# A change to a kernel

A Trainium2 kernel in raw Bass. Each change is traced through the code before it is run; then its result is given, and at the end why.

## The inputs

From the reference program:

~~~python
kernel_name = 'mk_hybrid_d2_jaxref_r8_92e97d'
~~~

The reference program's inputs, by name, type and shape:

~~~text
L0_attn_a_x_bld: float32 [2, 1024, 128]
L0_attn_a_Wq: float32 [128, 16, 64]
L0_attn_a_Wkv_down: float32 [128, 32]
L0_attn_a_Wk_up: float32 [32, 16, 64]
L0_attn_a_Wv_up: float32 [32, 16, 64]
L0_attn_a_Wout: float32 [16, 64, 128]
L0_attn_b_norm_w: float32 [128]
L0_attn_b_skip_w: float32 [256, 128]
L0_attn_b_in_w: float32 [256, 128]
L0_attn_b_conv_w: float32 [256, 4]
L0_attn_b_conv_b: float32 [256]
L0_attn_b_wd1: float32 [64, 256]
L0_attn_b_wd2: float32 [256, 64]
L0_attn_b_wd2_b: float32 [256]
L0_attn_b_wb: float32 [16, 256]
L0_attn_b_wc: float32 [16, 256]
L0_attn_b_A_log: float32 [256, 16]
L0_attn_b_W_D: float32 [256]
L0_attn_b_out_w: float32 [128, 256]
L0_ffn_W_fc: float32 [512, 128]
L0_ffn_W_proj: float32 [128, 512]
L1_attn_a_gamma: float32 [1, 1, 128]
L1_attn_a_beta: float32 [1, 1, 128]
L1_attn_a_w_qkv: float32 [128, 384]
L1_attn_a_w_out: float32 [128, 128]
L1_attn_a_b_out: float32 [128]
L1_attn_b_w_qkv: float32 [128, 384]
L1_attn_b_b_qkv: float32 [384]
L1_attn_b_w_proj: float32 [128, 128]
L1_attn_b_b_proj: float32 [128]
L1_ffn_Wg: float32 [8, 128, 512]
L1_ffn_Wu: float32 [8, 128, 512]
L1_ffn_Wd: float32 [8, 512, 128]
~~~

## The kernel

This version passes the check below. Parts that the changes do not touch are left out, as marked.

~~~python
from contextlib import ExitStack
import numpy as np
import concourse.bass as bass
from concourse import mybir
ALU = mybir.AluOpType
ACT = mybir.ActivationFunctionType
AX = mybir.AxisListType.X
F32 = mybir.dt.float32
F32R = mybir.dt.float32r
BF16 = mybir.dt.bfloat16
P = 128
B, L, D = 2, 1024, 128
T = B * L
NB = T // P
LB = L // P
EPS = 1e-5
MASKED = -3.0e38
AF_WORDS, AR_WORDS = 21 * 1024 - 640, 17664
def wait(eng, sem, n):
    if n > 0:
        eng.wait_ge(sem, n)
class Chain:
    def __init__(self, eng, sem):
        self.eng, self.sem, self.n = eng, sem, 0
# ... lines 25 to 33 left out
def f32(ap):
    return ap.bitcast(F32)
def build(nc, a, out, upto=8):
    ctx = ExitStack()
    with ctx:
        def sb(name, shape, dt=F32):
            return ctx.enter_context(nc.sbuf_tensor(name, shape, dt))
        def sem(name):
            return ctx.enter_context(nc.semaphore(name))
        ps = ctx.enter_context(nc.psum_tensor("ps", [P, 8, 512], F32))
        def bank(i, n=1):
            return ps[:, i:i + n, :].rearrange("p b c -> p (b c)")
        ident = sb("ident", [P, P])
# ... lines 47 to 61 left out
        hc = sb("hc", [P, 2, L])
        one6 = sb("one6", [P, 512 + P], F32R)
        negm6 = sb("negm6", [P, 4, 64], BF16)
        with nc.sbuf_tensor("AF_rounded", [P, AF_WORDS], F32R) as AF_R:
            with nc.sbuf_tensor("AR", [P, AR_WORDS], F32R) as AR:
# ... lines 67 to 108 left out
        def ln_dve(dve, link, s, per_batch=None):
# ... lines 110 to 224 left out
        def ln_tiles_norm_act(act, k, tiles):
            h = tiles[0] // HB
            act.wait_ge(ln_shift, k + 1)
            for t in tiles:
                act.activation(R[:, t, :], X[:, t, :], ACT.Identity, scale=rstd[:, t:t + 1],
                               bias=shift[:, t:t + 1]).then_inc(ln_norm, 1)
# ... lines 231 to 253 left out
        tf, tr = carver(AF, AF_WORDS), carver(AR, AR_WORDS)
# ... lines 255 to 547 left out
        def s0_act(act, link):
# ... lines 549 to 558 left out
            for r in range(2):
                act.activation(a32.rearrange("p (j r c) -> p j r c", r=2, c=LD)[:, :, r, :],
                               bank(5 + 2 * r)[:, 0:256].rearrange("p (j c) -> p j c", j=8), ACT.Copy,
                               scale=HD ** -0.5).then_inc(chain_act, 1)
# ... lines 563 to 657 left out
        def s0_dve(dve, link):
# ... lines 659 to 669 left out
            def item(x):
                i = AT[x]
                o = bank(i % 3)
                if x[0] == "q":
# ... lines 674 to 676 left out
                    dve.tensor_tensor(ql[:, k, :], o, f32(qh[:, k, :]), ALU.subtract).then_inc(s0_af, 1)
                elif x[0] == "n":
# ... lines 679 to 682 left out
                    dve.tensor_tensor(nl[0:16, u % 2, :], o[0:16, 0:P], f32(nh[0:16, u % 2, :]),
                                      ALU.subtract).then_inc(s0_af, 1)
                elif x[0] == "z":
                    u = x[1]
                    dve.wait_ge(s0_rz, u + 1)
                    dve.scalar_tensor_tensor(out=s0_t, in0=o, scalar=-1.0, in1=s0_r, op0=ALU.mult,
                                             op1=ALU.mult).then_inc(s0_af, 1)
# ... lines 690 to 692 left out
                    dve.scalar_tensor_tensor(out=s0_o, in0=s0_t, scalar=2.0, in1=bank(6 + u % 2), op0=ALU.add,
                                             op1=ALU.mult).then_inc(s0_oc, 1)
                elif x[0] == "y":
# ... lines 696 to 698 left out
                    dve.tensor_tensor(xb, xb, o[:, 0:256], ALU.add).then_inc(x_done, 1)
# ... lines 700 to 738 left out
        tf, tr = carver(AF, AF_WORDS), carver(AR, AR_WORDS)
# ... lines 740 to 742 left out
        for k in range(2):
# ... lines 744 to 746 left out
            tf, tr = carver(AF, AF_WORDS), carver(AR, AR_WORDS)
# ... lines 748 to 797 left out
        def fc_weights_dve(dve, k):
            dve.wait_ge(s1_fhi, k + 1)
            dve.tensor_tensor(FC[k]["lo"], bank(2), f32(FC[k]["hi"]), ALU.subtract).then_inc(s1_flo, 1)
# ... lines 801 to 824 left out
        def fc_squares(dve, k, i):
            for c in range(FF):
# ... lines 827 to 830 left out
                dve.scalar_tensor_tensor(out=FC[k]["h"][:, i % 2, c, :], in0=up_bank(n), scalar=0.0,
                                         in1=FC[k]["r"][:, n % 4, :], op0=ALU.max, op1=ALU.mult).then_inc(s1_h, 1)
        def fc_spikes(dve, link, k, i):
# ... lines 834 to 839 left out
            dve.scalar_tensor_tensor(out=c, in0=y, scalar=THR[-1], in1=c, op0=ALU.is_gt,
                                     op1=ALU.add).then_inc(s1_yc, 1)
            dve.wait_ge(s1_yc, n + 1)
            xs = X[:, 4 * i:4 * i + 4, :].rearrange("p t d -> p (t d)")
            dve.scalar_tensor_tensor(out=xs, in0=c, scalar=1.0 / len(THR), in1=xs, op0=ALU.mult,
                                     op1=ALU.add).then_inc(x_done, 1)
# ... lines 846 to 1020 left out
        tf, tr = carver(AF, AF_WORDS), carver(AR, AR_WORDS)
# ... lines 1022 to 1107 left out
        def moe_out_dve(dve, k, i, o):
            dve.wait_ge(m_tr, NT * k + i + 1)
            xs = X[:, 4 * i:4 * i + 4, :].rearrange("p t d -> p (t d)")
            dve.tensor_tensor(xs, xs, o, ALU.add).then_inc(x_done, 1)
# ... lines 1112 to 1167 left out
        def moe_split_dve(dve, k, l):
            n = LOAD0[k] + l
            dve.wait_ge(m_wh, n + 1)
            dve.tensor_tensor(low_of(n), raw_of(n), f32(high_of(n)), ALU.subtract).then_inc(m_wl, 1)
# ... lines 1172 to 1192 left out
        def moe_dve(dve, link, s):
            k = (s - 5) // 2
            def finish(n):
                m = PER * k + n
                dve.wait_ge(m_hh, m + 1)
                dve.tensor_tensor(MHL[k][m % 3], MH[k][m % 3], f32(MHH[k][m % 3]),
                                  ALU.subtract).then_inc(m_hl, 1)
            def total(q):
# ... lines 1201 to 1206 left out
                else:
                    dve.tensor_tensor(macc[:, i, :], macc[:, i, :], o, ALU.add).then_inc(m_acc, 1)
            for n in range(PER):
# ... lines 1210 to 1212 left out
                dve.tensor_tensor(MH[k][m % 3], bank(2 + m % 2), MSG[k][m % 3], ALU.mult).then_inc(m_h, 1)
# ... lines 1214 to 1218 left out
                    moe_split_dve(dve, k, SPLIT_AT[k][n - 1])
                if s == 5:
                    s4_end_dve(dve, link, n)
                    s6_ready_dve(dve, link, n)
                else:
                    s7_join_dve(dve, link, n)
            finish(PER - 1)
            total(NE * NT - 1)
            if s == 7:
                for i in (2, 3):
                    moe_out_dve(dve, k, i, bank(2 + i))
# ... lines 1230 to 1246 stand in the diff
        cb = tf(EC)
        db = tf(EC)
        wdd = tf(EC)
        raws = tf(5 * E2)
        wd1_raw = raws[:, 0:E2]
# ... lines 1252 to 1279 stand in the diff
        xc = [xc_a, by_c(XH_plain[:, :])]
# ... lines 1281 to 1287 stand in the diff
        s2_wc = sem("s2_wc")
        s2_wl = sem("s2_wl")
        s2_in = sem("s2_in")
        s2_ina = sem("s2_ina")
        s2_conv = sem("s2_conv")
# ... lines 1293 to 1299 stand in the diff
        s2_rl = sem("s2_rl")
        s2_zc = sem("s2_zc")
# ... lines 1302 to 1313 stand in the diff
        s2_hc = sem("s2_hc")
# ... lines 1315 to 1324 stand in the diff
            q.dma_start(sw_raw, a[pb + "skip_w"].rearrange("(c p) d -> p c d", p=P)).then_inc(s2_w, 16)
            q.dma_start(iw_raw, a[pb + "in_w"].rearrange("(c p) d -> p c d", p=P)).then_inc(s2_w, 16)
            q.dma_start(cw, a[pb + "conv_w"].rearrange("(c p) k -> p c k", p=P)).then_inc(s2_w, 16)
            for t, n in by_channel:
                q.dma_start(t.unsqueeze(2), a[pb + n].rearrange("(c p a) -> p c a", p=P, a=1),
                            allow_slow_non_contiguous=True).then_inc(s2_w, 16)
            q.dma_start(wd1_raw[0:DT], a[pb + "wd1"]).then_inc(s2_w, 16)
# ... lines 1332 to 1364 stand in the diff
            ln_half_rstd2(pool, link, s, 0)
            pool.wait_ge(s2_wc, 8)
            pool.memset(raws[:, 0:KW - 1], 0.0).then_inc(s2_sel, 1)
# ... lines 1368 to 1401 stand in the diff
            for c in range(EC):
                pe.transpose(bank(0)[:, P * c:P * c + P], iw_raw[:, c, :], ident[:, :])
# ... lines 1404 to 1412 stand in the diff
                pe.transpose(bank(1)[:, P * c:P * c + P], ow_raw[:, P * c:P * c + P], ident[:, :])
                pe.transpose(bank(1)[:, 256 + NS * c:256 + NS * c + NS], wb_raw[0:NS, P * c:P * c + P],
                             ident[0:NS, 0:NS])
                ins = pe.transpose(bank(1)[:, 320 + NS * c:320 + NS * c + NS], wc_raw[0:NS, P * c:P * c + P],
                                   ident[0:NS, 0:NS])
            ins.then_inc(s2_wT, 1)
        def in_bank(n):
            return bank((6, 7, 4, 5)[n % 4])
        def s2_pe(pe, s):
            pe.wait_ge(s1_h, 16)
            def project_in(n):
                kind, b, c, i = IN_SEQ[n]
                pe.wait_ge(ln_lo, 4 * s + 2 * b + i + 1)
                wait(pe, s2_ina, n - 3)
# ... lines 1427 to 1429 left out
                mm3(pe, in_bank(n), (w[0][:, P * c:P * c + P], w[1][:, P * c:P * c + P]),
                    xt(L * b + 512 * i, 512)).then_inc(s2_in, 1)
# ... lines 1432 to 1435 left out
                ln_quarter_pe(pe, s, i, bank(i - 2))
            for n in range(8, 16):
                project_in(n)
            def x_project(b):
                pe.wait_ge(s2_xc, 2 * b + 2)
                if b:
                    pe.wait_ge(s2_ina, 16)
                for i in range(2):
                    for c in range(EC):
                        ins = pe.matmul(bank((2, 4)[b] + i)[0:XB, :], wcat[:, c, :],
                                        xc[b][:, c, 512 * i:512 * i + 512], start=c == 0, stop=c == EC - 1)
# ... lines 1447 to 1498 stand in the diff
                for t in range(LB):
                    for c in range(EC):
# ... lines 1501 to 1516 stand in the diff
            act.activation(inT[0], bank(0)[:, 0:256], ACT.Copy).then_inc(s2_wc, 1)
            act.activation(skT[0], bank(0)[:, 256:512], ACT.Copy).then_inc(s2_wc, 1)
# ... lines 1519 to 1525 stand in the diff
            act.activation(owT, bank(1)[:, 0:256].rearrange("p (c d) -> p c d", c=EC), ACT.Copy).then_inc(s2_wc, 1)
            for lo, o in ((DT, 256), (DT + NS, 320)):
# ... lines 1528 to 1534 stand in the diff
                if kind == 0:
                    act.activation(xp[b][c][:, KW - 1 + 512 * i:KW - 1 + 512 * i + 512], in_bank(n),
                                   ACT.Copy).then_inc(s2_ina, 1)
                else:
                    act.activation(sk[b][:, c, 512 * i:512 * i + 512], in_bank(n), ACT.Silu).then_inc(s2_ina, 1)
            def silu(b):
                for c in range(EC):
                    act.wait_ge(s2_conv, 2 * b + c + 1)
                    act.activation(xc[b][:, c, :], uu[:, c, :], ACT.Silu, bias=cb[:, c:c + 1]).then_inc(s2_xc, 1)
            def take_x(b):
                for i in range(2):
                    act.wait_ge(s2_dr, 2 * b + i + 1)
                    act.activation(dtr[b][0:XB, 512 * i:512 * i + 512], bank((2, 4)[b] + i)[0:XB, :],
# ... lines 1548 to 1559 left out
            for n in range(4):
                c, i = n // 2, n % 2
                act.wait_ge(s2_z, n + 1)
                act.activation(sp_e[:, 1 - c, 512 * i:512 * i + 512], bank(Z_BANK[0][n]), ACT.Abs,
                               bias=db[:, c:c + 1]).then_inc(s2_ab, 1)
# ... lines 1565 to 1567 left out
            def soft(p, step):
                b, c = p // EC, p % EC
                e = sp_e[:, 1 - p % 2, :]
                if step == 0 and b:
                    wait(act, s2_add, p - 1)
                    link(act.activation(e, dl[b][:, c, :], ACT.Abs))
                    act.activation(dl[b][:, c, :], dl[b][:, c, :], ACT.Relu).then_inc(chain_act, 1)
                    link.n += 1
                if step == 1:
                    if b == 0:
                        act.wait_ge(s2_ab, 2 * c + 2)
                    link(act.activation(e, e, ACT.Exp, scale=-1.0))
# ... lines 1580 to 1620 stand in the diff
            dve.tensor_tensor(skT[1], bank(0)[:, 256:512], f32(skT[0]), ALU.subtract).then_inc(s2_wl, 1)
        def s2_dve(dve, link, s):
            def conv(b, c):
                dve.wait_ge(s2_ina, 8 * b + 2 * c + 2)
                if b:
                    dve.wait_ge(s2_xc, c + 1)
                x = xp[b][c]
                link(dve.tensor_scalar(uu[:, c, :], x[:, 0:L], cw[:, c, 0:1], None, ALU.mult))
                for k in range(1, KW):
                    ins = dve.scalar_tensor_tensor(out=uu[:, c, :], in0=x[:, k:k + L],
                                                   scalar=cw[:, c, k:k + 1], in1=uu[:, c, :],
                                                   op0=ALU.mult, op1=ALU.add)
                    if k < KW - 1:
                        link(ins)
# ... lines 1635 to 1641 stand in the diff
            conv(0, 1)
            for i in (2, 3):
                ln_gained_dve(dve, s, i)
            conv(1, 0)
            conv(1, 1)
            for n in range(4):
                c, i = n // 2, n % 2
# ... lines 1649 to 1671 stand in the diff
                xb = X[:, LB * b:LB * b + LB, :].rearrange("p t d -> p (t d)")
# ... lines 1673 to 1693 stand in the diff
        tf, tr = carver(AF, AF_WORDS), carver(AR, AR_WORDS)
        tf(16624)
        tr(16640)
        w4_raw = tf(3 * D)
        wo4_raw = tf(D)
        wq4T = tf(P)
        bout4 = tf(D)
        head_mask = tf(P)
        k4e = tf(L)
        k4t = tf(LB, P)
        v4 = tf(LB, P)
# ... lines 1705 to 1709 left out
        w4h, w4l = tr(3 * D), tr(3 * D)
        g4h, g4l = tr(P), tr(P)
# ... lines 1712 to 1730 left out
        def s4_weight_pe(pe):
            pe.wait_ge(s4_w, 48)
            pe.transpose(bank(0)[:, 0:P], w4_raw[:, 0:D], ident[:, :]).then_inc(s4_wt, 1)
# ... lines 1734 to 1738 left out
        def s4_weights_dve(dve):
            dve.wait_ge(s4_wh, 2)
            dve.tensor_tensor(w4l, w4_raw, f32(w4h), ALU.subtract).then_inc(s4_wl, 1)
        def s4_keys_pe(pe, b, first):
            pe.wait_ge(s4_wl, 1)
            pe.wait_ge(s1_h, 32)
            for i in range(2):
                pe.wait_ge(ln_lo, 4 * 4 + 2 * b + i + 1)
                ins = mm3(pe, bank(first + i), (w4h[:, D:2 * D], w4l[:, D:2 * D]), xt(L * b + 512 * i, 512))
# ... lines 1748 to 1751 left out
        def s4_exp_act(act, b, o):
            act.wait_ge(s4_m, b + 1)
            act.activation(k4e, o, ACT.Exp, bias=k4m[:, b:b + 1], accum_out=k4s[:, b:b + 1]).then_inc(s4_e, 1)
        def s4_values_pe(pe, b, first):
            if b:
                pe.wait_ge(s4_e, b + 1)
            for t in range(LB):
                ins = mm3(pe, bank(first + t // 4)[:, P * (t % 4):P * (t % 4) + P], xt(L * b + P * t, P),
# ... lines 1760 to 1767 left out
        def s4_transpose_pe(pe, b, first):
# ... lines 1769 to 1771 left out
            for t in range(LB):
                ins = pe.transpose(bank(first + t // 4)[:, P * (t % 4):P * (t % 4) + P], k4e[:, P * t:P * t + P],
                                   ident[:, :])
# ... lines 1775 to 1778 left out
        def s4_context_pe(pe, b, o):
# ... lines 1780 to 1782 left out
            for t in range(LB):
                ins = pe.matmul(o, v4[:, t, :], k4t[:, t, :], start=t == 0, stop=t == LB - 1)
            ins.then_inc(s4_c, 1)
        def s4_mask_dve(dve, b, o):
            dve.wait_ge(s4_c, 3 * b + 1)
            dve.wait_ge(s4_mask, H4)
            dve.tensor_tensor(ctxm, o, head_mask, ALU.mult).then_inc(s4_cm, 1)
# ... lines 1790 to 1792 left out
        def s4_scale_dve(dve, b, o):
            dve.wait_ge(s4_c, 3 * b + 2)
            dve.tensor_scalar(m2, o, k4r[:, b:b + 1], HD4 ** -0.5, ALU.mult, ALU.mult).then_inc(s4_cm, 1)
# ... lines 1796 to 1801 left out
        def s4_fold_dve(dve, b, o):
            dve.wait_ge(s4_cm, 4 * b + 3)
            dve.tensor_tensor(g4l, o, f32(g4h), ALU.subtract).then_inc(s4_cm, 1)
# ... lines 1805 to 1898 left out
        tf, tr = carver(AF, AF_WORDS), carver(AR, AR_WORDS)
        trf, tp = carver(AF_R, AF_WORDS), carver(AR_plain, AR_WORDS)
# ... lines 1901 to 1986 left out
        def make(pe, n, job, at):
            wait(pe, s6_st, n - 1 if at is None else n)
            if at is not None:
                pe.wait_ge(ln_lo, 4 * 6 + 2 + sum(1 for x in LN_AT if x < at))
                pe.wait_ge(x_done, X_AFTER[6] + at // LB)
# ... lines 1992 to 2014 left out
        def stack(dve, n, job, at):
# ... lines 2016 to 2020 left out
            elif job[0] == "k":
                _, b, x, i = job
                dve.scalar_tensor_tensor(out=k6[b][:, x, 512 * i:512 * i + 512],
                                         in0=f32(hi6_r[:, n % 2, :]), scalar=lo_k, in1=o,
                                         op0=ALU.mult, op1=ALU.add).then_inc(s6_st, 1)
            else:
                _, c, x = job
                wait(dve, s6_sc, 4 * (c - 1))
                dve.scalar_tensor_tensor(out=qs6[c % 2][:, x, :], in0=f32(hi6_r[:, n % 2, :]), scalar=lo_q, in1=o,
                                         op0=ALU.mult, op1=ALU.add).then_inc(s6_st, 1)
# ... lines 2031 to 2052 left out
        def scatter_part(act, link, g, i):
            if i == 0:
                act.wait_ge(s6_st, MADE[("q", g // 4, SS - 1)] + 1)
                act.wait_ge(s6_z, 6 if g < 2 else 7)
                wait(act, s6_s, 2 * LB * (g - 2))
# ... lines 2058 to 2108 left out
        def s6_ready_dve(dve, link, n):
            if 43 <= n < 43 + 2 * SS:
# ... lines 2111 to 2113 left out
                dve.tensor_tensor(rep_l[:, w, :].rearrange("p (i c d) -> p i c d", i=HS, c=4),
                                  src[:, w % SS].unsqueeze(2).to_broadcast([P, HS, 4, HD6]),
                                  f32(rep_h[:, w, :]).rearrange("p (i c d) -> p i c d", i=HS, c=4),
                                  ALU.subtract).then_inc(s6_wl, 1)
            if 51 <= n < 51 + 2 * SS:
# ... lines 2119 to 2121 left out
                dve.tensor_tensor(b6[32:33, P * w:P * w + P].rearrange("p (i c d) -> p i c d", i=HS, c=4),
                                  bsrc[:, w % SS].unsqueeze(2).to_broadcast([1, HS, 4, HD6]),
                                  f32(b6[0:1, P * w:P * w + P]).rearrange("p (i c d) -> p i c d", i=HS, c=4),
                                  ALU.subtract).then_inc(s6_wl, 1)
            if n == 59:
                dve.wait_ge(s6_wh, 4 * SS + 1)
                dve.tensor_tensor(bv6[32:33], b6_raw[0:1, 2 * D:3 * D], f32(bv6[0:1]), ALU.subtract).then_inc(s6_wl, 1)
            if n == 60:
                dve.wait_ge(s6_wh, 4 * SS + 2)
                dve.tensor_tensor(wv_l, w6_raw[:, 2 * D:3 * D], f32(wv_h), ALU.subtract).then_inc(s6_wl, 1)
            if n == 61:
# ... lines 2133 to 2136 left out
                for i, column in enumerate((lo_q, lo_k)):
                    dve.tensor_scalar(minus6[:, i, :], ident[:, :], column, None, ALU.mult).then_inc(s6_minus, 1)
# ... lines 2139 to 2171 left out
        def s6_pool(pool, link, s):
# ... lines 2173 to 2175 left out
            for m in range(NTI):
# ... lines 2177 to 2189 left out
                pool.tensor_tensor(p6[m % 3].rearrange("p (j q i) -> p j q i", j=HJ, i=2),
                                   e6[m % 4].rearrange("p (j q i) -> p j q i", j=HJ, i=2),
                                   w6i[:, m % 2, :].unsqueeze(1).unsqueeze(3).to_broadcast([P, HJ, P, 2]),
                                   ALU.mult).then_inc(s6_pp, 1)
        def project(pe, g):
            pe.wait_ge(s6_ot, g + 1)
            o = bank(6 + g % 2)[:, 0:P]
            for x in range(SS):
                pe.matmul(o, ot6[:, g % 2, P * x:P * x + P], wp6[:, x, :], start=x == 0, stop=False)
            pe.matmul(o, ones_row[0:1, :], bp6[0:1, :], start=False, stop=True).then_inc(s6_o, 1)
        def pv(pe, m, part):
# ... lines 2201 to 2214 left out
            if part == 1:
# ... lines 2216 to 2218 left out
                if m in LN_AT:
                    wait(pe, s6_st, jobs_before(m))
                    pe.wait_ge(ln_lo, 4 * 6 + 2 + sum(1 for at in LN_AT if at < m))
                    pe.wait_ge(x_done, X_AFTER[6] + m // LB)
# ... lines 2223 to 2265 left out
        def s6_pe(pe, s):
# ... lines 2267 to 2280 left out
            def subtract(j):
# ... lines 2282 to 2417 left out
        def _(pool):
            link = Chain(pool, chain_pool)
            link(pool.memset(ident[:, :], 0.0))
            link(pool.affine_select(out=ident[:, :], in_=ident[:, :], compare_op=ALU.not_equal, fill=1.0,
                                    base=0, pattern=[[-1, P]], channel_multiplier=1))
            link(pool.tensor_copy(ident_bf[:, :], ident[:, :]))
            link(pool.memset(causal_bf[:, :], 0.0))
            link(pool.affine_select(out=causal_bf[:, :], in_=causal_bf[:, :], compare_op=ALU.is_ge, fill=MASKED,
                                    base=0, pattern=[[-1, P]], channel_multiplier=1))
            link(pool.memset(causalT_bf, 0.0))
            link(pool.affine_select(out=causalT_bf, in_=causalT_bf, compare_op=ALU.is_ge, fill=MASKED,
                                    base=0, pattern=[[1, P]], channel_multiplier=-1))
# ... lines 2430 to 2485 left out
~~~

## The check

Each version is built for the chip and then run in the instruction-level simulator with its race detector on. The run must end, and the outputs must be finite and agree with the reference within bounds. A version can fail by a data race, a semaphore race, a deadlock, NaN or inf, wrong values, a read of memory that it has not written, or a refusal by the build. The simulator fills memory that was never written with NaN and refuses most reads of bytes that still belong to an earlier tile. The race detector takes semaphore waits and drains, with what follows from them, as order. Queue order serves between TensorE's matmuls and transposes, except in the row-tile case below; on another engine it does not order a compute instruction's write after an earlier compute instruction's read, whatever the distance. It also counts as data races, when nothing orders them, two engines on one PSUM bank and 32-partition quadrant, reads included; two matmuls from different row tiles of one tiling mode into one bank and quadrant; and two Pool instructions in which different Q7 cores both read or both write the same 16 partitions, the cores being counted from each operand's start partition. A wait on an engine's compute instruction covers its earlier compute instructions. Most reads of SBUF or PSUM bytes last written under another tensor's name are refused, padding included.

## Change 1, to the kernel above

~~~diff
--- before.py
+++ after.py
@@ -1230,17 +1230,16 @@
                 dve.wait_ge(x_done, X_AFTER[s + 1])
         E2, NS, DT, KW = 256, 16, 64, 4
         EC = E2 // P
-        EG = P // NS
-        NG = P // EG
         NP = B * EC
-        NU = NP * NG
+        NJ = B * NS
+        NU = EC * NJ
         XB = DT + 2 * NS
-        AR_USED = 4 * EC * P + NG * P + 4 * EC * L
+        AR_USED = 4 * EC * P + P * NS + 4 * EC * L
+        E_ACT = 6
         tf, tr = carver(AF, AF_WORDS), carver(AR, AR_USED)
         xp_a = tf(EC, L + 8)
         dl = [tf(EC, L), tf(EC, L)]
-        bbs = [tf(L), tf(L)]
-        ccs = [tf(L), tf(L)]
+        crow = [tf(L), tf(L), tf(L), tf(L)]
         sw_raw = tf(EC, D)
         iw_raw = tf(EC, D)
         cw = tf(EC, KW)
@@ -1252,28 +1251,31 @@
         wd2_raw = raws[:, E2:E2 + EC * DT].rearrange("p (c r) -> p c r", c=EC)
         wb_raw = raws[:, E2 + P:2 * E2 + P]
         wc_raw = raws[:, 2 * E2 + P:3 * E2 + P]
-        al_raw = raws[:, 3 * E2 + P:3 * E2 + 2 * P]
+        al_raw = raws[:, 3 * E2 + P:3 * E2 + P + EC * NS]
         ow_raw = raws[:, 4 * E2:5 * E2]
         wcat = tf(EC, XB)
         wd2T = tf(E2)
-        negA = tf(EC * NG)
+        negA = tf(EC * NS)
         owT = tf(EC, D)
-        gather = tf(4, 32)
+        bT = [tf(LB, NS), None]
         dA = tf(2, L)
         uu = tf(2, L)
         hs = tf(2, L)
         pre = tf(L + 8)
+        bT[1] = tf(LB, NS)
         inT = [tr(EC * P), tr(EC * P)]
         skT = [tr(EC * P), tr(EC * P)]
-        spread = tr(NG, P)
-        dlh, dll = tr(EC, L), tr(EC, L)
-        dxh, dxl = tr(EC, L), tr(EC, L)
         tp = carver(AR_plain, AR_WORDS)
-        tp(AR_USED)
+        tp(4 * EC * P)
+        dxT = [tp(LB, E2), tp(LB, E2)]
+        inputs = [tp(LB, E2), tp(LB, E2)]
+        dx = tp(EC, L)
         xc_a = tp(EC, L)
         sk_a = tp(EC, L)
         dtr_b = tp(L)
-        hcs = [hc[:, 0, :], hc[:, 1, :], dA[:, 0, :], dA[:, 1, :]]
+        hcs = [hc[:, 0, :], hc[:, 1, :], uu[:, 0, :], uu[:, 1, :]]
+        hss = [hs[:, 0, :], hs[:, 1, :], pre[:, 0:L]]
+        decays = [xp_a[:, 0, 0:L], xp_a[:, 1, 0:L], dA[:, 0, :]]
         def by_c(v):
             return v.rearrange("p (c l) -> p c l", c=EC)
         xp = [[xp_a[:, c, :] for c in range(EC)], [pre, raws[:, 0:L + 8]]]
@@ -1281,7 +1283,6 @@
         sk = [sk_a, by_c(XN[:, :, :].rearrange("p t d -> p (t d)"))]
         sp_e = by_c(XL_plain[:, :])
         dtr = [dA[:, 1, :], dtr_b]
-        dxp = [dA[:, 0, :]] + [pre[:, 0:L]] * (NP - 1)
         s2_w = sem("s2_w")
         s2_sel = sem("s2_sel")
         s2_wT = sem("s2_wT")
@@ -1293,7 +1294,6 @@
         s2_xc = sem("s2_xc")
         s2_dr = sem("s2_dr")
         s2_drc = sem("s2_drc")
-        s2_bd = sem("s2_bd")
         s2_cd = sem("s2_cd")
         s2_z = sem("s2_z")
         s2_ab = sem("s2_ab")
@@ -1302,12 +1302,13 @@
         s2_sp = sem("s2_sp")
         s2_add = sem("s2_add")
         s2_mul = sem("s2_mul")
-        s2_hid = sem("s2_hid")
-        s2_hix = sem("s2_hix")
-        s2_lod = sem("s2_lod")
-        s2_lox = sem("s2_lox")
-        s2_pd = sem("s2_pd")
-        s2_px = sem("s2_px")
+        s2_bt = sem("s2_bt")
+        s2_btc = sem("s2_btc")
+        s2_xt = sem("s2_xt")
+        s2_xtc = sem("s2_xtc")
+        s2_ua = sem("s2_ua")
+        s2_ud = sem("s2_ud")
+        s2_up = sem("s2_up")
         s2_dA = sem("s2_dA")
         s2_u = sem("s2_u")
         s2_h = sem("s2_h")
@@ -1315,10 +1316,12 @@
         s2_yg = sem("s2_yg")
         s2_y2 = sem("s2_y2")
         s2_o = sem("s2_o")
-        ORDER = [NG // 4 * j + r for r in range(NG // 4) for j in range(4)]
+        READY_AT = {9: (2, 0), 11: (2, 1), 15: (3, 0), 17: (3, 1)}
+        SOFT_AT = {2 + n: (2 + n // 3, n % 3) for n in range(6)}
+        TURN_AT = {EC * 11 + c: c for c in range(EC)}
         N2W = 14
         IN_SEQ = [(kind, b, c, i) for kind, b in ((0, 0), (1, 0), (0, 1), (1, 1)) for c in range(EC) for i in range(2)]
-        Z_BANK = [(0, 1, 2, 3), (6, 7, 2, 3)]
+        Z_BANK = [(0, 1, 2, 3), (6, 7, 4, 5)]
         def s2_load_weights(q):
             pb = "L0_attn_b_"
             by_channel = [(cb, "conv_b"), (db, "wd2_b"), (wdd, "W_D")]
@@ -1332,33 +1335,21 @@
             q.dma_start(wd2_raw, a[pb + "wd2"].rearrange("(c p) r -> p c r", p=P)).then_inc(s2_w, 16)
             q.dma_start(wb_raw[0:NS], a[pb + "wb"]).then_inc(s2_w, 16)
             q.dma_start(wc_raw[0:NS], a[pb + "wc"]).then_inc(s2_w, 16)
-            q.dma_start(al_raw[0:EC * NG], a[pb + "A_log"].rearrange("(g e) n -> g (e n)", e=EG)).then_inc(s2_w, 16)
+            q.dma_start(al_raw.rearrange("p (c n) -> p c n", c=EC),
+                        a[pb + "A_log"].rearrange("(c p) n -> p c n", p=P)).then_inc(s2_w, 16)
             q.dma_start(ow_raw, a[pb + "out_w"]).then_inc(s2_w, 16)
             q.dma_start(gain[:, 0:1], a[pb + "norm_w"].rearrange("(p a) -> p a", a=1)).then_inc(s2_w, 16)
             q.dma_start(gain[:, 1:2], a["L1_attn_a_gamma"].rearrange("a b (p c) -> p (a b c)", c=1)).then_inc(s2_w, 16)
             q.dma_start(gain[:, 2:3], a["L1_attn_a_beta"].rearrange("a b (p c) -> p (a b c)", c=1)).then_inc(s2_w, 16)
         def s2_load(q, s):
-            for b in range(B):
+            for j in range(NJ):
+                b, n = j // NS, j % NS
                 q.wait_ge(s2_drc, 2 * b + 2)
-                wait(q, s2_bd, 16 * EG * b)
-                wait(q, s2_cd, 16 * EG * b)
-                for e in range(EG):
-                    q.dma_start(bbs[b][NS * e:NS * e + NS], dtr[b][DT:DT + NS]).then_inc(s2_bd, 16)
-                for e in range(EG):
-                    q.dma_start(ccs[b][NS * e:NS * e + NS], dtr[b][DT + NS:XB]).then_inc(s2_cd, 16)
+                wait(q, s2_hc, EC * (j - 3))
+                q.dma_start(crow[j % 4].unsqueeze(1),
+                            dtr[b][DT + NS + n:DT + NS + n + 1, :].unsqueeze(1).to_broadcast([1, P, L])).then_inc(s2_cd, 16)
         def s2_consts(pool, link, s):
             pool.wait_ge(x_done, X_AFTER[s - 1])
-            link(pool.memset(hc[:, :, :], 0.0))
-            z = hc[:, :, :].rearrange("p a b -> p (a b)")
-            pool.affine_select(out=spread.rearrange("p g (e n) -> p g e n", e=EG),
-                               in_=z.rearrange("p (g e n) -> p g e n", g=NG, e=EG),
-                               compare_op=ALU.not_equal, fill=1.0, base=0,
-                               pattern=[[-EG, NG], [-1, EG], [0, NS]], channel_multiplier=1).then_inc(s2_sel, 1)
-            link(pool.memset(gather, 1.0))
-            link(pool.affine_select(out=gather, in_=gather, compare_op=ALU.is_ge, fill=0.0, base=0,
-                                    pattern=[[EG * NS, 4], [-NS, 32]], channel_multiplier=1))
-            link(pool.affine_select(out=gather, in_=gather, compare_op=ALU.is_ge, fill=0.0, base=NS - 1,
-                                    pattern=[[-EG * NS, 4], [NS, 32]], channel_multiplier=-1))
             pool.memset(xp_a[:, :, 0:KW - 1], 0.0).then_inc(s2_sel, 1)
             pool.memset(pre[:, 0:KW - 1], 0.0).then_inc(s2_sel, 1)
             ln_half_rstd(pool, link, s, 0)
@@ -1368,34 +1359,37 @@
             ln_half_rstd(pool, link, s, 1)
             ln_half_rstd2(pool, link, s, 1)
         def s2_pool(pool, link, s):
-            def ready(p, n):
-                b, c = p // EC, p % EC
-                x = dl[b][:, c, :]
-                if n == 3:
+            def ready(p, step):
+                c = p % EC
+                x = dl[1][:, c, :]
+                if step == 0:
                     pool.wait_ge(s2_sp, p + 1)
-                    pool.wait_ge(s2_rl, 4)
+                    pool.wait_ge(s2_add, p)
                     pool.tensor_tensor(x, x, sp_e[:, 1 - p % 2, :], ALU.add).then_inc(s2_add, 1)
-                if n == 5:
+                if step == 1:
                     pool.wait_ge(s2_add, p + 1)
-                    wait(pool, s2_lox, p)
-                    wait(pool, s2_conv, B * EC)
-                    pool.tensor_tensor(dxp[p], x, xc[b][:, c, :], ALU.mult).then_inc(s2_mul, 1)
-                if n == 8:
-                    pool.wait_ge(s2_hid, p + 1)
-                    wait(pool, s2_pd, NG * (p - 1))
-                    pool.tensor_tensor(dll[:, c, :], x, f32(dlh[:, c, :]), ALU.subtract).then_inc(s2_lod, 1)
-                if n == 11:
-                    pool.wait_ge(s2_hix, p + 1)
-                    wait(pool, s2_px, NG * (p - 1))
-                    pool.tensor_tensor(dxl[:, c, :], dxp[p], f32(dxh[:, c, :]), ALU.subtract).then_inc(s2_lox, 1)
-            for u in range(NU):
-                pool.wait_ge(s2_h, u + 1)
-                if u % (EC * NG) == 0:
-                    pool.wait_ge(s2_cd, 16 * EG * (u // (EC * NG) + 1))
-                wait(pool, s2_yg, u - 3)
-                pool.tensor_tensor(hcs[u % 4], hs[:, u % 2, :], ccs[u // (EC * NG)], ALU.mult).then_inc(s2_hc, 1)
-                if u // NG + 1 < NP:
-                    ready(u // NG + 1, u % NG)
+                    pool.wait_ge(s2_mul, p)
+                    pool.wait_ge(s2_xt, EC)
+                    pool.tensor_tensor(dx[:, c, :], x, xc[1][:, c, :], ALU.mult).then_inc(s2_mul, 1)
+            def inputs_last(j):
+                b, n = j // NS, j % NS
+                pool.wait_ge(s2_xtc, EC * (b + 1))
+                pool.wait_ge(s2_btc, b + 1)
+                wait(pool, s2_u, EC * (j - 1))
+                pool.tensor_tensor(inputs[j % 2][:, LB - 1, :], dxT[b][:, LB - 1, :],
+                                   bT[b][:, LB - 1, n:n + 1].to_broadcast([P, E2]), ALU.mult).then_inc(s2_up, 1)
+            inputs_last(0)
+            inputs_last(1)
+            for k in range(NU):
+                j = k // EC
+                pool.wait_ge(s2_h, k + 1)
+                pool.wait_ge(s2_cd, 16 * (j + 1))
+                wait(pool, s2_yg, k - 3)
+                pool.tensor_tensor(hcs[k % 4], hss[k % 3], crow[j % 4], ALU.mult).then_inc(s2_hc, 1)
+                if k % EC == 0 and j + 2 < NJ:
+                    inputs_last(j + 2)
+                if k in READY_AT:
+                    ready(*READY_AT[k])
         def s2_weights_pe(pe):
             pe.wait_ge(s2_w, 16 * (N2W + 1))
             pe.wait_ge(ln_lo, 4 * 1 + 4)
@@ -1404,9 +1398,8 @@
                 pe.transpose(bank(0)[:, 256 + P * c:256 + P * c + P], sw_raw[:, c, :], ident[:, :])
             for c in range(EC):
                 pe.transpose(bank(1)[:, DT * c:DT * c + DT], wd1_raw[0:DT, P * c:P * c + P], ident[0:DT, 0:DT])
-                pe.transpose(bank(1)[0:DT, P + P * c:2 * P + P * c], wd2_raw[:, c, :], ident[:, :])
-            pe.transpose(bank(1)[:, 384:384 + EC * NG], al_raw[0:EC * NG, :],
-                         ident[0:EC * NG, 0:EC * NG]).then_inc(s2_wT, 1)
+                ins = pe.transpose(bank(1)[0:DT, P + P * c:2 * P + P * c], wd2_raw[:, c, :], ident[:, :])
+            ins.then_inc(s2_wT, 1)
         def s2_weights_pe_rest(pe):
             pe.wait_ge(s2_wc, 5)
             for c in range(EC):
@@ -1447,52 +1440,52 @@
                     ins.then_inc(s2_dr, 1)
             def delta(b):
                 pe.wait_ge(s2_drc, 2 * b + 2)
+                if b:
+                    pe.wait_ge(s2_btc, 1)
                 for n in range(4):
                     c, i = n // 2, n % 2
-                    if b and n == 2:
-                        pe.wait_ge(s2_ab, 4)
-                        pe.wait_ge(s2_rl, 4)
                     pe.matmul(bank(Z_BANK[b][n]), wd2T[0:DT, P * c:P * c + P], dtr[b][0:DT, 512 * i:512 * i + 512],
                               start=True, stop=True).then_inc(s2_z, 1)
-            x_project(0)
-            delta(0)
-            x_project(1)
-            delta(1)
-            def decay(k):
-                p, n = k // NG, k % NG
-                c, g = p % EC, ORDER[n]
+            def turn_b(b):
+                if b:
+                    pe.wait_ge(s2_zc, 4)
+                else:
+                    pe.wait_ge(s2_ina, 16)
+                for t in range(LB):
+                    ins = pe.transpose(bank(6)[:, NS * t:NS * t + NS], dtr[b][DT:DT + NS, P * t:P * t + P],
+                                       ident[DT:DT + NS, DT:DT + NS])
+                ins.then_inc(s2_bt, 1)
+            def turn_x(b, c):
+                pe.wait_ge(s2_mul, EC * b + c + 1)
+                for t in range(LB):
+                    ins = pe.transpose(bank(2 * c, 2)[:, P * t:P * t + P], dx[:, c, P * t:P * t + P], ident[:, :])
+                ins.then_inc(s2_xt, 1)
+            def drive(k):
+                j, c = k // EC, k % EC
+                if c == 0:
+                    pe.wait_ge(s2_ua, E_ACT * (j + 1))
+                    pe.wait_ge(s2_ud, j + 1)
+                    pe.wait_ge(s2_up, j + 1)
+                if k in TURN_AT:
+                    pe.wait_ge(s2_xtc, EC + TURN_AT[k] + 1)
+                wait(pe, s2_h, k - 1)
+                for t in range(LB):
+                    ins = pe.transpose(bank(2 * c, 2)[:, P * t:P * t + P], inputs[j % 2][:, t, P * c:P * c + P],
+                                       ident[:, :])
+                ins.then_inc(s2_u, 1)
+            def collect(k):
+                b, n, c = k // (EC * NS), k // EC % NS, k % EC
+                pe.wait_ge(s2_hc, k + 1)
                 if n == 0:
-                    pe.wait_ge(s2_lod, p + 1)
-                if k == 1:
                     pe.wait_ge(s2_zc, 4)
-                wait(pe, s2_h, k - 1)
+                    if b:
+                        pe.wait_ge(s2_y2, c + 1)
+                    elif c:
+                        pe.wait_ge(s2_btc, 2)
                 for i in range(2):
-                    o = bank(2 * (k % 2) + i)
-                    pe.matmul(o, spread[:, g, :], dlh[:, c, 512 * i:512 * i + 512], start=True, stop=False)
-                    ins = pe.matmul(o, spread[:, g, :], dll[:, c, 512 * i:512 * i + 512], start=False, stop=True)
-                ins.then_inc(s2_pd, 1)
-            def drive(k):
-                p, n = k // NG, k % NG
-                c, g = p % EC, ORDER[n]
-                if n == 0:
-                    pe.wait_ge(s2_lox, p + 1)
-                wait(pe, s2_u, k)
-                for i in range(2):
-                    o = bank(4 + i)
-                    pe.matmul(o, spread[:, g, :], dxh[:, c, 512 * i:512 * i + 512], start=True, stop=False)
-                    ins = pe.matmul(o, spread[:, g, :], dxl[:, c, 512 * i:512 * i + 512], start=False, stop=True)
-                ins.then_inc(s2_px, 1)
-            def collect(k):
-                pe.wait_ge(s2_hc, k + 2)
-                if k % NG == 0:
-                    wait(pe, s2_y2, k // NG)
-                for i in range(2):
-                    for m in range(2):
-                        g = ORDER[k % NG + m]
-                        j, r = g // 4, g % 4
-                        ins = pe.matmul(bank(6 + i)[32 * j:32 * j + 32, :], gather[:, r, :],
-                                        hcs[(k + m) % 4][:, 512 * i:512 * i + 512], start=r == 0, stop=r == 3)
-                ins.then_inc(s2_yg, 2)
+                    ins = pe.matmul(bank(4 + 2 * c + i), ident[:, :], hcs[k % 4][:, 512 * i:512 * i + 512],
+                                    start=n == 0, stop=n == NS - 1)
+                ins.then_inc(s2_yg, 1)
             def project(b):
                 pe.wait_ge(s2_y2, EC * (b + 1))
                 pe.wait_ge(s2_h, NU - 1 + b)
@@ -1501,16 +1494,28 @@
                         ins = pe.matmul(bank(2 * b + t // 4)[:, P * (t % 4):P * (t % 4) + P],
                                         dl[b][:, c, P * t:P * t + P], owT[:, c, :], start=c == 0, stop=c == EC - 1)
                 ins.then_inc(s2_o, 1)
-            decay(0)
+            x_project(0)
+            delta(0)
+            turn_b(0)
+            x_project(1)
+            pe.wait_ge(s2_ab, 4)
+            pe.wait_ge(s2_rl, 4)
+            turn_x(0, 0)
+            turn_x(0, 1)
+            delta(1)
             drive(0)
+            drive(1)
             for k in range(NU):
-                if k + 1 < NU:
-                    decay(k + 1)
-                    drive(k + 1)
-                if k >= 2 and k % 2 == 0:
-                    collect(k - 2)
-            project(0)
-            collect(NU - 2)
+                if k == NU - 2:
+                    project(0)
+                if k + 2 < NU:
+                    if k + 2 in TURN_AT:
+                        pe.wait_ge(s2_h, k + 1)
+                        turn_x(1, TURN_AT[k + 2])
+                    drive(k + 2)
+                if k == 1:
+                    turn_b(1)
+                collect(k)
             project(1)
         def s2_weights_act(act, link):
             act.wait_ge(s2_wT, 1)
@@ -1519,7 +1524,7 @@
             act.activation(wcat[:, :, 0:DT], bank(1)[:, 0:P].rearrange("p (c r) -> p c r", c=EC),
                            ACT.Copy).then_inc(s2_wc, 1)
             act.activation(wd2T[0:DT], bank(1)[0:DT, P:P + E2], ACT.Copy).then_inc(s2_wc, 1)
-            link(act.activation(negA, bank(1)[:, 384:384 + EC * NG], ACT.Exp))
+            link(act.activation(negA, al_raw, ACT.Exp))
             act.activation(negA, negA, ACT.Copy, scale=-1.0).then_inc(s2_wc, 1)
         def s2_weights_act_rest(act):
             act.wait_ge(s2_wT, 2)
@@ -1528,7 +1533,7 @@
                 act.activation(wcat[:, :, lo:lo + NS], bank(1)[:, o:o + EC * NS].rearrange("p (c n) -> p c n", c=EC),
                                ACT.Copy).then_inc(s2_wc, 1)
         def s2_act(act, link, s):
-            act.wait_ge(s2_sel, 4)
+            act.wait_ge(s2_sel, 3)
             def project_in(n):
                 kind, b, c, i = IN_SEQ[n]
                 act.wait_ge(s2_in, n + 1)
@@ -1580,41 +1585,52 @@
                 if step == 2:
                     act.wait_ge(chain_act, link.n)
                     act.activation(e, e, ACT.Ln, bias=1.0).then_inc(s2_sp, 1)
-            def high(p):
-                b, c = p // EC, p % EC
-                act.wait_ge(s2_add, p + 1)
-                wait(act, s2_pd, NG * (p - 1))
-                act.activation(dlh[:, c, :], dl[b][:, c, :], ACT.Copy).then_inc(s2_hid, 1)
-            def high_x(p):
-                c = p % EC
-                act.wait_ge(s2_mul, p + 1)
-                wait(act, s2_px, NG * (p - 1))
-                act.activation(dxh[:, c, :], dxp[p], ACT.Copy).then_inc(s2_hix, 1)
-            soft(0, 1)
-            soft(0, 2)
+            def take_turned(b, c):
+                act.wait_ge(s2_xt, EC * b + c + 1)
+                act.activation(dxT[b][:, :, P * c:P * c + P], bank(2 * c, 2).rearrange("p (t d) -> p t d", t=LB),
+                               ACT.Copy).then_inc(s2_xtc, 1)
+            def inputs_first(j):
+                b, n = j // NS, j % NS
+                act.wait_ge(s2_xtc, EC * (b + 1))
+                act.wait_ge(s2_btc, b + 1)
+                wait(act, s2_u, EC * (j - 1))
+                for t in range(E_ACT):
+                    act.activation(inputs[j % 2][:, t, :], dxT[b][:, t, :], ACT.Identity,
+                                   scale=bT[b][:, t, n:n + 1], bias=0.0).then_inc(s2_ua, 1)
+            def decay(k):
+                b, n, c = k // (EC * NS), k // EC % NS, k % EC
+                act.wait_ge(s2_add, EC * b + c + 1)
+                wait(act, s2_h, k - 2)
+                act.activation(decays[k % 3], dl[b][:, c, :], ACT.Exp,
+                               scale=negA[:, NS * c + n:NS * c + n + 1]).then_inc(s2_dA, 1)
+            for c in range(EC):
+                soft(c, 1)
+                soft(c, 2)
             take_x(1)
-            high(0)
-            high_x(0)
-            for n in (2, 3, 0, 1):
+            for c in range(EC):
+                take_turned(0, c)
+            inputs_first(0)
+            decay(0)
+            decay(1)
+            inputs_first(1)
+            for n in range(4):
                 c, i = n // 2, n % 2
                 act.wait_ge(s2_z, 4 + n + 1)
                 act.activation(dl[1][:, c, 512 * i:512 * i + 512], bank(Z_BANK[1][n]), ACT.Identity,
                                bias=db[:, c:c + 1]).then_inc(s2_zc, 1)
-            for k in range(NU):
-                act.wait_ge(s2_pd, k + 1)
-                o = bank(2 * (k % 2), 2)
-                G = k // NG % EC * NG + ORDER[k % NG]
-                act.activation(o, o, ACT.Exp, scale=negA[:, G:G + 1]).then_inc(s2_dA, 1)
-                p, n = k // NG + 1, k % NG
-                if p < NP:
-                    if p == EC and n == 0:
-                        act.wait_ge(s2_zc, 4)
-                    if n in (0, 1, 2):
-                        soft(p, n)
-                    if n == 7:
-                        high(p)
-                    if n == 10:
-                        high_x(p)
+            act.wait_ge(s2_zc, 4)
+            for j in range(NJ):
+                if j + 1 < NJ:
+                    decay(EC * (j + 1))
+                if j + 2 < NJ:
+                    inputs_first(j + 2)
+                if j + 1 < NJ:
+                    decay(EC * (j + 1) + 1)
+                if j in SOFT_AT:
+                    soft(*SOFT_AT[j])
+                for c in range(EC):
+                    if EC * (j + 1) + c in TURN_AT:
+                        take_turned(1, c)
         def s2_weights_dve(dve):
             dve.wait_ge(s2_wc, 2)
             dve.tensor_tensor(inT[1], bank(0)[:, 0:256], f32(inT[0]), ALU.subtract).then_inc(s2_wl, 1)
@@ -1635,7 +1651,7 @@
                 ins.then_inc(s2_conv, 1)
             ln_tiles_stats(dve, link, range(HB, NB))
             ln_half_aggr(dve, link, 1)
-            dve.wait_ge(s2_sel, 4)
+            dve.wait_ge(s2_sel, 3)
             conv(0, 0)
             ln_half_center(dve, link, s, 1)
             ln_half_rescale(dve, link, s, 1)
@@ -1649,23 +1665,29 @@
                 dve.wait_ge(s2_ab, n + 1)
                 dve.tensor_scalar(dl[0][:, c, 512 * i:512 * i + 512], bank(Z_BANK[0][n]), db[:, c:c + 1], 0.0,
                                   ALU.add, ALU.max).then_inc(s2_rl, 1)
+            dve.wait_ge(s2_bt, 1)
+            dve.tensor_copy(bT[0].rearrange("p t n -> p (t n)"), bank(6)[:, 0:LB * NS]).then_inc(s2_btc, 1)
             dve.wait_ge(s2_rl, 4)
-            dve.wait_ge(s2_sp, 1)
-            x = dl[0][:, 0, :]
-            dve.tensor_tensor(x, x, sp_e[:, 1, :], ALU.add).then_inc(s2_add, 1)
-            dve.wait_ge(s2_add, 1)
-            dve.tensor_tensor(dxp[0], x, xc[0][:, 0, :], ALU.mult).then_inc(s2_mul, 1)
-            dve.wait_ge(s2_hid, 1)
-            dve.tensor_tensor(dll[:, 0, :], x, f32(dlh[:, 0, :]), ALU.subtract).then_inc(s2_lod, 1)
-            dve.wait_ge(s2_mul, 1)
-            dve.wait_ge(s2_hix, 1)
-            dve.tensor_tensor(dxl[:, 0, :], dxp[0], f32(dxh[:, 0, :]), ALU.subtract).then_inc(s2_lox, 1)
+            for c in range(EC):
+                x = dl[0][:, c, :]
+                dve.wait_ge(s2_sp, c + 1)
+                dve.tensor_tensor(x, x, sp_e[:, 1 - c, :], ALU.add).then_inc(s2_add, 1)
+                dve.wait_ge(s2_add, c + 1)
+                dve.tensor_tensor(dx[:, c, :], x, xc[0][:, c, :], ALU.mult).then_inc(s2_mul, 1)
+            def inputs_middle(j):
+                b, n = j // NS, j % NS
+                dve.wait_ge(s2_xtc, EC * (b + 1))
+                dve.wait_ge(s2_btc, b + 1)
+                wait(dve, s2_u, EC * (j - 1))
+                for t in range(E_ACT, LB - 1):
+                    ins = dve.tensor_scalar(inputs[j % 2][:, t, :], dxT[b][:, t, :], bT[b][:, t, n:n + 1], None,
+                                            ALU.mult)
+                ins.then_inc(s2_ud, 1)
             def gate(p):
                 b, c = p // EC, p % EC
-                dve.wait_ge(s2_yg, NG * (p + 1))
-                dve.wait_ge(s2_lox, p + 1)
+                dve.wait_ge(s2_yg, EC * (NS * (b + 1) - 1) + c + 1)
                 link(dve.scalar_tensor_tensor(out=dl[b][:, c, :], in0=xc[b][:, c, :], scalar=wdd[:, c:c + 1],
-                                              in1=bank(6, 2), op0=ALU.mult, op1=ALU.add))
+                                              in1=bank(4 + 2 * c, 2), op0=ALU.mult, op1=ALU.add))
                 dve.tensor_tensor(dl[b][:, c, :], dl[b][:, c, :], sk[b][:, c, :], ALU.mult).then_inc(s2_y2, 1)
             def add(b):
                 dve.wait_ge(s2_o, b + 1)
@@ -1673,21 +1695,24 @@
                 rb_ = R[:, LB * b:LB * b + LB, :].rearrange("p t d -> p (t d)")
                 link(dve.tensor_tensor(xb, xb, bank(2 * b, 2), ALU.add))
                 dve.tensor_tensor(xb, xb, rb_, ALU.add).then_inc(x_done, 1)
+            inputs_middle(0)
+            inputs_middle(1)
             for k in range(NU):
-                wait(dve, s2_h, k - 1)
-                dve.wait_ge(s2_px, k + 1)
-                if k % (EC * NG) == 0:
-                    dve.wait_ge(s2_bd, 16 * EG * (k // (EC * NG) + 1))
-                dve.tensor_tensor(uu[:, k % 2, :], bank(4, 2), bbs[k // (EC * NG)], ALU.mult).then_inc(s2_u, 1)
                 dve.wait_ge(s2_u, k + 1)
                 dve.wait_ge(s2_dA, k + 1)
-                wait(dve, s2_hc, k - 1)
-                dve.tensor_tensor_scan(hs[:, k % 2, :], bank(2 * (k % 2), 2), uu[:, k % 2, :], 0.0,
+                wait(dve, s2_hc, k - 2)
+                dve.tensor_tensor_scan(hss[k % 3], decays[k % 3], bank(2 * (k % EC), 2), 0.0,
                                        ALU.mult, ALU.add).then_inc(s2_h, 1)
-                if k % NG == 1 and k > NG:
-                    gate(k // NG - 1)
+                if k == 1:
+                    dve.wait_ge(s2_bt, 2)
+                    dve.tensor_copy(bT[1].rearrange("p t n -> p (t n)"), bank(6)[:, 0:LB * NS]).then_inc(s2_btc, 1)
+                if k % EC == EC - 1 and k // EC + 2 < NJ:
+                    inputs_middle(k // EC + 2)
+                if k in (EC * NS, EC * NS + 1):
+                    gate(k - EC * NS)
             add(0)
-            gate(NP - 1)
+            for c in range(EC):
+                gate(EC + c)
             add(1)
             dve.wait_ge(x_done, X_AFTER[s] + 2)
         H4, HD4 = 4, 32
~~~

### Trace

1. The hunks in order.
   - Constants: `NU = EC * NJ` replaces `NP * NG`. `AR_USED` uses `P * NS`, `E_ACT = 6` is new, and `crow` (four slots) replaces `bbs`/`ccs`.
   - Carving: `al_raw` becomes [128, 32]. `gather` becomes `bT[0]`, and `bT[1]` comes after `pre`. `spread`, `dlh` and the others become `dxT`, `inputs`, `dx` in `AR_plain`. `hcs`, `hss`, `decays` are remapped.
   - Semaphores: `s2_bd`, `s2_hid`, `s2_pd` and relatives go. `s2_bt`, `s2_btc`, `s2_xt`, `s2_xtc`, `s2_ua`, `s2_ud`, `s2_up` come.
   - Loads: the `A_log` layout changes, and `s2_load` becomes 32 row broadcasts on `s2_cd`.
   - Pool: the `hc` constants go, and `ready`, `inputs_last` and the product loop change.
   - PE: `turn_b`, `turn_x`, `drive`, `collect` on banks 0-7.
   - ACT: `take_turned`, `inputs_first`, `decay`; `s2_sel` 3.
   - DVE: `inputs_middle`, a scan reading PSUM directly, `gate` on bank 4+2c.

2. Constants and space. EG was 8 and NG 16, so NU was 4*16 = 64; now it is 2*32 = 64. AR: 1024 + 4096 (`dxT`) + 4096 (`inputs`) + 2048 (`dx`) = 11264, and `AR_USED` is 1024 + 2048 + 8192 = 11264, so `xc_a` keeps its place. AF by the printed sizes: 12798 words through `owT`, 128 for `bT[0]`, 3*2048, 1032, 128, giving 20230 of 20864. It fits, and offsets before `bT[1]` do not move.

3. Weights. Does `s2_w` still reach its total? The DMAs are sw, iw, cw, three by channel, wd1, wd2, wb, wc, al, ow, three gains: 15, and PE waits for 16*15. `al_raw` covers words 896 to 928 of `raws`, clear of `wc_raw` (640 to 896) and `ow_raw` (from 1024). ACT reads it after `s2_wT` 1, which PE raises after the full `s2_w`. `negA` column NS*c+n agrees with the "p c n" layout.

4. `s2_sel`. The increments left are the memsets of `xp_a`, `pre` and `raws`: three. Both waiters use 3. Closed.

5. Banks at the start. `delta(0)` uses 0-3. `turn_b(0)` takes bank 6 after `s2_ina` 16. `turn_x(0, c)` takes 2c, 2c+1 after `s2_ab` 4 and `s2_rl` 4, so both readers of Z are done. `delta(1)` uses 6, 7, 4, 5: bank 6 was copied (`s2_btc` 1), and banks 4, 5 were taken by `take_x(1)` (`s2_drc` 4). `drive(0)` waits `s2_ua` 6, and ACT issues those after waiting `s2_xtc` 2. No conflict.

6. Collect. k = 0 waits `s2_zc` 4 and uses banks 4, 5. At k = 1, `turn_b(1)` fills bank 6 after `s2_zc` 4; DVE copies it after scan 1, and `collect(1)` waits `s2_btc` 2. At k = 32, 33 it waits `s2_y2` 1, 2, which `gate` raises after scans 32, 33; scan 33 needs drive 33, issued at k = 31. No cycle.

7. Does the turn of batch 1 deadlock? `TURN_AT` is {22: 0, 23: 1}. At k = 20 PE waits `s2_h` 21, then `s2_mul` 3. Pool gives that at k = 11 after `s2_sp` 3, which ACT gives at j = 4. `take_turned(1, 0)` sits at j = 10, after `inputs_first(12)`, which needs `s2_u` 22; drive 21 has been issued at k = 19. `drive(22)` then waits `s2_xtc` 3. All of these can be met.

8. Ring reuse. `inputs[j % 2]` waits `s2_u` 2*(j-1), covering both drives of j-2. `decays[k % 3]` waits `s2_h` k-2, covering scan k-3. `hss[k % 3]` waits `s2_hc` k-2, covering product k-3. `hcs[k % 4]` waits `s2_yg` k-3, covering collect k-4. Counts agree. The scan takes one PSUM input and one SBUF input, which the Trainium skill's limit of one PSUM tensor input allows.

9. `crow` slot reuse. `wait(q, s2_hc, EC * (j - 3))`: for j = 4 this is 2, both products of j = 0, the last readers of slot 0. The overwrite is ordered. The source row lies in `dtr[b]`, and `s2_drc` 2b+2 covers its writes. Its `dA[:, 1, :]` is not in the `decays` ring, so the row survives.

10. Does the count on `s2_cd` identify which broadcast has landed? The issuing lines are `q.dma_start(crow[j % 4].unsqueeze(1), ...).then_inc(s2_cd, 16)`. For j = 0, 1, 2, 3 the `s2_hc` wait has an argument of -6, -4, -2, 0, and `wait` skips all four. `s2_drc` 2 is the same for all of them. So four DMAs are in flight together on one semaphore. Pool at k = 0 does `pool.wait_ge(s2_cd, 16 * (j + 1))`, that is 16, then reads `crow[0]`.

11. Test whether queue order closes that. The Trainium skill's DMA page states that a DMA's 16 is made of up to sixteen separate engine completions, and that two DMAs in flight sharing one semaphore can satisfy a wait for the earlier through completions of the later; it asks for one semaphore per in-flight slot. Same queue does not order completion. Thus 16 can be made of, say, 10 from j = 0 and 6 from j = 1, with part of `crow[0]` unwritten. The wait for 32 is met likewise by parts of j = 1, 2, 3.

12. Does another wait cover it? The product's other waits on Pool are `s2_h` and `s2_yg`; neither descends from the broadcast. The removed block had `wait(q, s2_cd, 16 * EG * b)` before the second batch, and Pool waited only for a whole batch, 128 then 256, so the second batch's increments followed all those that the wait for 128 counted. The new `s2_load` has no wait on `s2_cd` at all. In the middle, j = 10 is issued at `s2_hc` 14, which implies landings only through j = 6, so j = 7 to 10 may be open while Pool waits for 128. At the last trip all 512 are counted, and only that wait is sound.

13. Weighing. The counts of rings, banks and turns agree, and no cycle was found. The broadcast has destination [P, 1, L] against source [1, P, L]; element counts match, and whether the builder wants equal shapes is not shown. The surest fault is the first `s2_cd` wait, which different DMAs' increments can meet on the very first trip. The forecast is a semaphore race reported there.

Verdict before the run: it fails with a semaphore race (chance of passing: 22 in 100).

### Result

The version failed with a semaphore race.

~~~text
SemaphoreRace: Pool (I-731) waits for semaphore $177 s2_cd >= 16, which can be met by SP (I-235) (incremented it to 16) and also by SP (I-241) (incremented it to 64): on hardware the wait may pass after either.
~~~

## Trying a fix

Steps 10 and 11 found this fault: Pool's I-731 waits for `s2_cd` ($177) >= 16, while SP's I-235 and I-241 (to 16, to 64) are both in flight. Each `crow` slot needs its own semaphore; `s2_hc` already orders slot reuse.

~~~diff
--- before.py
+++ after.py
@@ -1295,5 +1295,5 @@
         s2_dr = sem("s2_dr")
         s2_drc = sem("s2_drc")
-        s2_cd = sem("s2_cd")
+        s2_cd = [sem("s2_cd%d" % i) for i in range(4)]
         s2_z = sem("s2_z")
         s2_ab = sem("s2_ab")
@@ -1348,5 +1348,5 @@
                 wait(q, s2_hc, EC * (j - 3))
                 q.dma_start(crow[j % 4].unsqueeze(1),
-                            dtr[b][DT + NS + n:DT + NS + n + 1, :].unsqueeze(1).to_broadcast([1, P, L])).then_inc(s2_cd, 16)
+                            dtr[b][DT + NS + n:DT + NS + n + 1, :].unsqueeze(1).to_broadcast([1, P, L])).then_inc(s2_cd[j % 4], 16)
         def s2_consts(pool, link, s):
             pool.wait_ge(x_done, X_AFTER[s - 1])
@@ -1384,5 +1384,5 @@
                 j = k // EC
                 pool.wait_ge(s2_h, k + 1)
-                pool.wait_ge(s2_cd, 16 * (j + 1))
+                pool.wait_ge(s2_cd[j % 4], 16 * (j // 4 + 1))
                 wait(pool, s2_yg, k - 3)
                 pool.tensor_tensor(hcs[k % 4], hss[k % 3], crow[j % 4], ALU.mult).then_inc(s2_hc, 1)
~~~

Row j raises `s2_cd[j % 4]` to 16 * (j // 4 + 1). Row j + 4 is issued after `s2_hc` reaches 2 * (j + 1), hence after both Pool waits for row j, so each count has one source. Three more semaphores are needed, but the change removed as many as it added. The main risks are a left-out use of `s2_cd` and a data race or wrong values hidden by the first message. The traced rings and banks favour a pass. Chance of passing: 77 in 100.

The patched version passed the check.

The pass confirms that four semaphores fit and that nothing else the check looks for was hidden behind the first message; the patched version was not run on a chip. The patch cures the fault: each wait now counts one slot's broadcasts. It adds no wait and keeps four `crow` rows in flight. No other printed wait needs mending: `s2_w` is shared too, but PE waits for its full total, 240.

## Why change 1 failed

The rule that decides is in the Trainium skill's DMA page: two DMAs in flight on one semaphore can fill each other's count. Before the change, `wait(q, s2_cd, 16 * EG * b)` held the second batch until all 128 of the first had arrived, so later increments followed the ones that Pool counted. By that page a chip could also be harmed, Pool multiplying by a partly landed row; not run.

The trace in hindsight. The forecast was right. Steps 10 to 12 decided it: the skipped `s2_hc` waits, the shared `s2_cd`, and no other wait covering the landing.

Step 12 is also right that only the wait for 512 is sound. While Pool waits for row j, the broadcasts through j + 3 may already be issued: at j = 3 the wait is for 64, and j = 4 needs only `s2_hc` 2, already raised. The wait for 256 at j = 15 is no exception, because beside `s2_hc` batch 1 is held only by `s2_drc` 4, and ACT runs `take_x(1)` before `decay(0)`, which the first scan needs.

The patched version settles step 13's doubt over the [P, 1, L] and [1, P, L] shapes: it keeps them and passes.

To carry over. Where a change turns one counted batch of DMAs into a ring of slots, check at each wait how many DMAs can be in flight on that semaphore: a count does not identify which slot has landed while a DMA that it does not include can be in flight beside one that it does. A partial total is sound where the later DMA is issued only after the counted ones have landed, or after the wait itself has passed.
